# A change to a kernel

A Trainium2 kernel in Tile for eight cores. Each change is traced through the code before it is run; then its result is given, and at the end why.

## The reference

~~~python
import numpy as np
import jax
import jax.numpy as jnp
def _softmax(x, axis=-1):
    return jax.nn.softmax(x, axis=axis)
def _gelu(x):
    return jax.nn.gelu(x, approximate=True)
def _silu(x):
    return jax.nn.silu(x)
def _sigmoid(x):
    return jax.nn.sigmoid(x)
def _layernorm(x, axis=-1, eps=1e-05):
    m = jnp.mean(x, axis=axis, keepdims=True)
    v = jnp.var(x, axis=axis, keepdims=True)
    return (x - m) / jnp.sqrt(v + eps)
def _scatter_add(tgt, idx, src, axis=0):
    return tgt.at[idx].add(src)
def _segment_sum(src, seg, n):
    return jax.ops.segment_sum(src, seg, n)
kernel_name = 'mk_adaln_d1_jaxref_r4_a2eb44'
def setup_float32(seed: int=0):
    np.random.seed(seed)
    _w = jnp.asarray
    def _L0_attn_setup():
        import jax, jax.numpy as jnp
        import numpy as np
        D_MODEL = 256
        N_HEADS = 16
        HEAD_DIM = D_MODEL // N_HEADS
        LORA_RANK = 16
        LORA_SCALING = 1.0 / LORA_RANK
        def lora_linear(x, w, a, b):
            return x @ w.T + LORA_SCALING * (x @ a.T @ b.T)
        key = jax.random.key(0)
        ks = jax.random.split(key, 14)
        B, S = (4, 512)
        def w(k, shape, scale=0.02):
            return jax.random.normal(k, shape, dtype=jnp.float32) * scale
        inp = {'x': jax.random.normal(ks[0], (B, S, D_MODEL), dtype=jnp.float32), 'wq': w(ks[1], (D_MODEL, D_MODEL)), 'aq': w(ks[2], (LORA_RANK, D_MODEL)), 'bq': w(ks[3], (D_MODEL, LORA_RANK)), 'wk': w(ks[4], (D_MODEL, D_MODEL)), 'ak': w(ks[5], (LORA_RANK, D_MODEL)), 'bk': w(ks[6], (D_MODEL, LORA_RANK)), 'wv': w(ks[7], (D_MODEL, D_MODEL)), 'av': w(ks[8], (LORA_RANK, D_MODEL)), 'bv': w(ks[9], (D_MODEL, LORA_RANK)), 'wo': w(ks[10], (D_MODEL, D_MODEL)), 'ao': w(ks[11], (LORA_RANK, D_MODEL)), 'bo': w(ks[12], (D_MODEL, LORA_RANK))}
        return inp
    _L0_attn_in = _L0_attn_setup()
    def _L0_ffn_setup():
        import jax, jax.numpy as jnp
        import numpy as np
        TOP_K = 2
        key = jax.random.key(0)
        ks = jax.random.split(key, 7)
        B_, S, D, F, E, R = (2, 512, 256, 1024, 4, 4)
        x = jax.random.normal(ks[0], (B_, S, D), dtype=jnp.float32)
        Wg = jax.random.normal(ks[1], (E, D), dtype=jnp.float32) * (1.0 / np.sqrt(D))
        bg = jnp.zeros((E,), dtype=jnp.float32)
        Wi = jax.random.normal(ks[2], (F, D), dtype=jnp.float32) * (1.0 / np.sqrt(D))
        Wo = jax.random.normal(ks[3], (D, F), dtype=jnp.float32) * (1.0 / np.sqrt(F))
        A = jax.random.normal(ks[4], (E, R, D), dtype=jnp.float32) * (1.0 / np.sqrt(D))
        Bm = jax.random.normal(ks[5], (E, F, R), dtype=jnp.float32) * 0.01
        return {'x': x, 'Wg': Wg, 'bg': bg, 'Wi': Wi, 'Wo': Wo, 'A': A, 'B': Bm}
    _L0_ffn_in = _L0_ffn_setup()
    _L0_c = _w((lambda *s: np.random.randn(*s).astype(np.float32) * 0.05)(8, 256))
    _L0_wmod = _w((lambda *s: np.random.randn(*s).astype(np.float32) * 0.05)(256, 6 * 256) * 256 ** (-0.5))
    _d = {'L0_attn_x': _L0_attn_in['x'], 'L0_attn_wq': _L0_attn_in['wq'], 'L0_attn_aq': _L0_attn_in['aq'], 'L0_attn_bq': _L0_attn_in['bq'], 'L0_attn_wk': _L0_attn_in['wk'], 'L0_attn_ak': _L0_attn_in['ak'], 'L0_attn_bk': _L0_attn_in['bk'], 'L0_attn_wv': _L0_attn_in['wv'], 'L0_attn_av': _L0_attn_in['av'], 'L0_attn_bv': _L0_attn_in['bv'], 'L0_attn_wo': _L0_attn_in['wo'], 'L0_attn_ao': _L0_attn_in['ao'], 'L0_attn_bo': _L0_attn_in['bo'], 'L0_ffn_Wg': _L0_ffn_in['Wg'], 'L0_ffn_bg': _L0_ffn_in['bg'], 'L0_ffn_Wi': _L0_ffn_in['Wi'], 'L0_ffn_Wo': _L0_ffn_in['Wo'], 'L0_ffn_A': _L0_ffn_in['A'], 'L0_ffn_B': _L0_ffn_in['B'], 'L0_c': _L0_c, 'L0_wmod': _L0_wmod}
    _x0 = _d['L0_attn_x']
    _d['L0_attn_x'] = jax.random.normal(jax.random.fold_in(jax.random.key(0), 1), (8, 1024, 256), dtype=_x0.dtype)
    del _x0
    return _d
def reference_float32(L0_attn_x, L0_attn_wq, L0_attn_aq, L0_attn_bq, L0_attn_wk, L0_attn_ak, L0_attn_bk, L0_attn_wv, L0_attn_av, L0_attn_bv, L0_attn_wo, L0_attn_ao, L0_attn_bo, L0_ffn_Wg, L0_ffn_bg, L0_ffn_Wi, L0_ffn_Wo, L0_ffn_A, L0_ffn_B, L0_c, L0_wmod):
    def _L0_attn_ref(x, wq, aq, bq, wk, ak, bk, wv, av, bv, wo, ao, bo):
        import jax, jax.numpy as jnp
        import numpy as np
        D_MODEL = 256
        N_HEADS = 16
        HEAD_DIM = D_MODEL // N_HEADS
        LORA_RANK = 16
        LORA_SCALING = 1.0 / LORA_RANK
        def lora_linear(x, w, a, b):
            return x @ w.T + LORA_SCALING * (x @ a.T @ b.T)
        B, S, _ = x.shape
        def split_heads(t):
            return t.reshape(B, S, N_HEADS, HEAD_DIM).transpose(0, 2, 1, 3)
        q = split_heads(lora_linear(x, wq, aq, bq))
        k = split_heads(lora_linear(x, wk, ak, bk))
        v = split_heads(lora_linear(x, wv, av, bv))
        scores = jnp.einsum('bhqd,bhkd->bhqk', q, k) / jnp.sqrt(jnp.float32(HEAD_DIM))
        causal = jnp.tril(jnp.ones((S, S), dtype=bool))
        scores = jnp.where(causal, scores, -jnp.inf)
        attn = jax.nn.softmax(scores, axis=-1)
        ctx = jnp.einsum('bhqk,bhkd->bhqd', attn, v)
        ctx = ctx.transpose(0, 2, 1, 3).reshape(B, S, D_MODEL)
        return lora_linear(ctx, wo, ao, bo)
    def _L0_ffn_ref(x, Wg, bg, Wi, Wo, A, B):
        import jax, jax.numpy as jnp
        import numpy as np
        TOP_K = 2
        E = Wg.shape[0]
        logits = jnp.einsum('bsd,ed->bse', x, Wg) + bg
        scores = jax.nn.softmax(logits, axis=-1)
        topv, topi = jax.lax.top_k(scores, TOP_K)
        w = jnp.sum(jax.nn.one_hot(topi, E, dtype=x.dtype) * topv[..., None], axis=-2)
        base = jnp.einsum('bsd,fd->bsf', x, Wi)
        lora_low = jnp.einsum('bsd,erd->bser', x, A)
        lora = jnp.einsum('bser,efr->bsef', lora_low, B)
        h = jax.nn.relu(base[:, :, None, :] + lora)
        expert_out = jnp.einsum('bsef,df->bsed', h, Wo)
        out = jnp.einsum('bse,bsed->bsd', w, expert_out)
        return out
    x = L0_attn_x
    mod = (_silu(L0_c) @ L0_wmod).reshape(L0_c.shape[0], 6, 1, -1)
    sa, ca, ga, sb, cb, gb = (mod[:, 0], mod[:, 1], mod[:, 2], mod[:, 3], mod[:, 4], mod[:, 5])
    ga = (2 * (ga >= 0) - 1) * jnp.maximum(jnp.abs(ga), 0.25)
    gb = (2 * (gb >= 0) - 1) * jnp.maximum(jnp.abs(gb), 0.25)
    h = _layernorm(x, axis=-1) * (1 + ca) + sa
    x = x + ga * _L0_attn_ref(h, L0_attn_wq, L0_attn_aq, L0_attn_bq, L0_attn_wk, L0_attn_ak, L0_attn_bk, L0_attn_wv, L0_attn_av, L0_attn_bv, L0_attn_wo, L0_attn_ao, L0_attn_bo)
    h = _layernorm(x, axis=-1) * (1 + cb) + sb
    x = x + gb * _L0_ffn_ref(h, L0_ffn_Wg, L0_ffn_bg, L0_ffn_Wi, L0_ffn_Wo, L0_ffn_A, L0_ffn_B)
    return x
_drawn_inputs = setup_float32
def setup_float32(seed=0):
    import zlib
    import numpy as np
    out = dict(_drawn_inputs(seed))
    spreads = {'L0_ffn_bg': (0.0, 0.8)}
    factors = {'L0_attn_wq': 8.0,
     'L0_attn_aq': 8.0,
     'L0_attn_bq': 8.0,
     'L0_attn_wk': 8.0,
     'L0_attn_ak': 8.0,
     'L0_attn_bk': 8.0,
     'L0_attn_wv': 8.0,
     'L0_attn_av': 8.0,
     'L0_attn_bv': 8.0,
     'L0_attn_wo': 8.0,
     'L0_attn_ao': 8.0,
     'L0_attn_bo': 8.0,
     'L0_ffn_Wg': 3.341,
     'L0_ffn_A': 8.0,
     'L0_ffn_B': 8.0}
    for name, (base, spread) in spreads.items():
        noise = np.random.default_rng([zlib.crc32(name.encode()), seed]).standard_normal(out[name].shape)
        drawn = base * np.exp(spread * noise) if base else spread * noise
        out[name] = jnp.asarray(drawn.astype(out[name].dtype))
    for name, factor in factors.items():
        out[name] = (out[name] * factor).astype(out[name].dtype)
    return out
def setup_inputs():
    return {k: jnp.asarray(v).astype(jnp.bfloat16) for k, v in setup_float32(0).items()}
def reference(**inputs):
    out = reference_float32(**{k: v.astype(jnp.float32) for k, v in inputs.items()})
    return jax.tree.map(lambda v: v.astype(jnp.bfloat16), out)
~~~

## The kernel

This version passes the check below. Parts that the changes do not touch are left out, as marked.

~~~python
import concourse.bass as bass
from concourse import mybir
BF = mybir.dt.bfloat16
F32 = mybir.dt.float32
ALU = mybir.AluOpType
AF = mybir.ActivationFunctionType
AX = mybir.AxisListType
PSUM = bass.MemoryType.PSUM
CW = 256
ORDER = (1, 2, 0, 3)
FIN = [(2, 3), (4, 5), (0, 1), (6,), (7,)]
SHIFT = 24.0
HIGH = 100.0
LOW = 46.0
LAG = 2
def input_shard_spec():
    b = ("core_a", "core_b", "hbm")
    return {"L0_attn_x": (b, None, None), "L0_c": (b, None)}
def kernel(tc, ins, outs):
    nc = tc.nc
    out = outs[0]
    x = ins["L0_attn_x"]
    ctxs = []
    def pool(*a, **k):
        p = tc.tile_pool(*a, **k)
        ctxs.append(p)
        return p.__enter__()
    cst = pool(name="cst", bufs=1)
# ... lines 29 to 34 left out
    def width(o):
        n = 1
        for d in o.shape[1:]:
            n *= d
        return n
    def mm(o, **k):
        pe_cols[0] += width(o)
        return nc.tensor.matmul(o, **k)
    def tr(o, i, idn):
        pe_cols[0] += width(o)
        return nc.tensor.transpose(o, i, idn)
    xs = big.tile([128, 8, 256], BF, name="xs")
    def ldx(a, b):
        nc.sync.dma_start(out=xs[:, a:b, :], in_=x[:, a * 128:b * 128].rearrange("o (t p) d -> p (o t) d", p=128))
    c2 = cst.tile([2, 128], BF, name="c2")
    wmod = big.tile([128, 2, 1536], BF, name="wmod")
    wsrc = ins["L0_wmod"].rearrange("(k p) n -> p k n", p=128)
    wraw = {n: big.tile([128, 2, 256], BF, name="w" + n) for n in "qkvo"}
    Aall = cst.tile([128, 256], BF, name="Aall")
    Ball = cst.tile([128, 2, 4, 32], BF, name="Ball")
    warm = cst.tile([1, 8], F32, name="warm")
    ones = cst.tile([128, 512], BF, name="ones")
    ident = cst.tile([128, 128], BF, name="ident")
    zer = cst.tile([128, 240], BF, name="zer")
# ... lines 59 to 63 left out
    nc.gpsimd.affine_select(out=ident[:], in_=ones[:, 0:128], compare_op=ALU.is_equal, fill=0.0, base=0,
                            pattern=[[-1, 128]], channel_multiplier=1)
    def lda(n, eng):
        i = "qkvo".index(n)
        eng.dma_start(out=Aall[32 * i:32 * i + 16, :], in_=ins["L0_attn_a" + n][:, :])
    def ldb(n, eng):
        i = "qkvo".index(n)
        eng.dma_start(out=Ball[:, :, i, 0:16], in_=ins["L0_attn_b" + n].rearrange("(t p) r -> p t r", p=128))
    def ldw(n):
        nc.sync.dma_start(out=wraw[n][:], in_=ins["L0_attn_w" + n].rearrange("(t p) d -> p t d", p=128))
# ... lines 74 to 92 left out
    WiS = big.tile([128, 8, 256], BF, name="WiS")
    nc.sync.dma_start(out=WiS[:], in_=ins["L0_ffn_Wi"].rearrange("(p j) d -> p j d", j=8))
    WoS = big.tile([128, 2, 1024], BF, name="WoS")
    nc.sync.dma_start(out=WoS[:], in_=ins["L0_ffn_Wo"].rearrange("(t p) f -> p t f", p=128))
    GA = cst.tile([128, 256], BF, name="GA")
    nc.gpsimd.memset(GA[:], 0.0)
    nc.sync.dma_start(out=GA[0:4, :], in_=ins["L0_ffn_Wg"][:, :])
    nc.sync.dma_start(out=GA[4:20, :], in_=ins["L0_ffn_A"].rearrange("e r d -> (e r) d"))
    Bf = cst.tile([128, 4, 8, 4], BF, name="Bf")
    nc.sync.dma_start(out=Bf[:], in_=ins["L0_ffn_B"].rearrange("e (p j) r -> p e j r", j=8))
    bgb = cst.tile([128, 4], BF, name="bgb")
    nc.sync.dma_start(out=bgb[:], in_=ins["L0_ffn_bg"][:].partition_broadcast(128))
    pj = cst.tile([128, 4], F32, name="pj")
    pmask = cst.tile([128, 2], F32, name="pmask")
    nc.gpsimd.memset(pj[:], 1.0)
    nc.gpsimd.affine_select(out=pj[:], in_=pj[:], pattern=[[-32, 4]], compare_op=ALU.is_ge, fill=0.0, base=0,
                            channel_multiplier=1)
    nc.gpsimd.affine_select(out=pj[:], in_=pj[:], pattern=[[32, 4]], compare_op=ALU.is_ge, fill=0.0, base=15,
                            channel_multiplier=-1)
    nc.vector.tensor_reduce(pmask[:, 0:1], pj[:], AX.X, ALU.add)
    nc.vector.tensor_scalar(pmask[:, 1:2], pmask[:, 0:1], -1.0, 1.0, ALU.mult, ALU.add)
    inj = cst.tile([128, 2], F32, name="inj")
    ij = cst.tile([128, 2, 4], F32, name="ij")
    nc.gpsimd.memset(ij[:], 1.0)
    nc.gpsimd.affine_select(out=ij[:], in_=ij[:], pattern=[[16, 2], [-32, 4]], compare_op=ALU.is_equal, fill=0.0, base=-16,
                            channel_multiplier=1)
    nc.vector.tensor_reduce(inj[:], ij[:], AX.X, ALU.add)
    injq = cst.tile([128, 2], F32, name="injq")
    nc.vector.tensor_scalar(injq[:], inj[:], -4.0 * SHIFT, None, ALU.mult)
    notinj = cst.tile([128, 2], F32, name="notinj")
    nc.vector.tensor_scalar(notinj[:], inj[:], -1.0, 1.0, ALU.mult, ALU.add)
    bo = cst.tile([128, 2, 16], BF, name="bo")
    nc.gpsimd.memset(bo[:], 1.0)
    nc.gpsimd.affine_select(out=bo[:], in_=bo[:], pattern=[[128, 2], [-16, 16]], compare_op=ALU.is_ge, fill=0.0, base=0,
                            channel_multiplier=1)
    nc.gpsimd.affine_select(out=bo[:], in_=bo[:], pattern=[[-128, 2], [16, 16]], compare_op=ALU.is_ge, fill=0.0, base=15,
                            channel_multiplier=-1)
    neg = cst.tile([128, 128], BF, name="neg")
    nc.gpsimd.memset(neg[:], -1e30)
    nc.gpsimd.affine_select(out=neg[:], in_=neg[:], pattern=[[1, 128]], compare_op=ALU.is_ge, fill=0.0, base=-1,
                            channel_multiplier=-1)
    mn = cst.tile([128, 2, 2, 128], BF, name="mn")
    nc.gpsimd.memset(mn[:], 0.0)
    thr = cst.tile([128, 4, 4], F32, name="thr")
    nc.vector.memset(thr[:], 1.2e-38)
    for e in range(1, 4):
        nc.vector.memset(thr[:, e, 0:e], 0.0)
    mhalf = cst.tile([128, 2], F32, name="mhalf")
    nc.vector.memset(mhalf[:], -0.5)
    Vc = [big.tile([128, 2, 16, 17], BF, name=f"V{c}") for c in range(4)]
    lo_t = [cst.tile([128, len(f), 128], BF, name=f"lo{i}") for i, f in enumerate(FIN)]
    Bp2 = [cst.tile([128, 8, 128], BF, name=f"Bp2{i}") for i in range(2)]
    sT = cst.tile([128, 2, 2], BF, name="sT")
    def mk_silu():
        th = cst.tile([2, 128], F32, name="th")
        nc.scalar.activation(th[:], c2[:], AF.Tanh, scale=0.5)
        sl = cst.tile([2, 128], F32, name="sl")
        nc.vector.scalar_tensor_tensor(sl[:], th[:], 1.0, c2[:], ALU.add, ALU.mult)
        sl2 = cst.tile([2, 2, 128], BF, name="sl2")
        nc.vector.tensor_scalar(sl2[:, 0, :], sl[:], 0.5, None, ALU.mult)
        nc.vector.scalar_tensor_tensor(sl2[:, 1, :], sl[:], 0.5, sl2[:, 0, :], ALU.mult, ALU.subtract)
        sT_ps = ps_a.tile([128, 4], BF, name="sT_ps", tag="a")
        for hl in range(2):
            tr(sT_ps[:, 2 * hl:2 * hl + 2], sl2[:, hl, :], ident[0:2, 0:2])
        nc.vector.tensor_copy(sT[:], sT_ps[:].rearrange("p (a b) -> p a b", a=2))
    modc = cst.tile([128, 8], F32, name="modc")
    def mod_cols(first, col0):
        ps = ps_a.tile([128, 4], F32, name="modps", tag="a")
        for jj in range(2):
            for dt in range(2):
                for k in range(2):
                    for hl in range(2):
                        mm(ps[:, 2 * jj + dt:2 * jj + dt + 1],
                                         lhsT=wmod[:, k, (first + jj) * 256 + dt * 128:(first + jj) * 256 + dt * 128 + 128],
                                         rhs=sT[:, hl, k:k + 1], start=(k + hl == 0), stop=(k + hl == 2))
        nc.vector.tensor_copy(modc[:, col0:col0 + 2], ps[:, 0:2])
        nc.vector.tensor_scalar(modc[:, col0 + 2:col0 + 4], ps[:, 2:4], 1.0, None, ALU.add)
    hT = big.tile([128, 2, 1024], BF, name="hT")
    h2T = big.tile([128, 2, 1024], BF, name="h2T")
    x2 = big.tile([128, 8, 256], F32, name="x2")
    def ln_stats(src, ts):
        n = len(ts)
        mv = wk_.tile([128, 2, 2], F32, name="mv", bufs=4)
        for i, t in enumerate(ts):
            st = wk_.tile([128, 6], F32, name="st", bufs=4)
            nc.vector.bn_stats(st[:], src[:, t, :])
            nc.vector.bn_aggr(mv[:, i, :], st[:])
        ve = wk_.tile([128, 2], F32, name="ve", bufs=4)
        nc.gpsimd.tensor_scalar(ve[:, 0:n], mv[:, 0:n, 1], 1.0, 1e-5, ALU.mult, ALU.add)
        rs = wk_.tile([128, 2], F32, name="rs", bufs=4)
        nc.gpsimd.tensor_tensor(rs[:, 0:n], ve[:, 0:n], mhalf[:, 0:n], ALU.pow)
        return mv, rs
    def ln_norm(src, ts, mv, rs):
        xn = wk_.tile([128, 2, 256], BF, name="xn", bufs=4)
        for i, t in enumerate(ts):
            nc.vector.tensor_scalar(xn[:, i, :], src[:, t, :], mv[:, i, 0:1], rs[:, i:i + 1], ALU.subtract, ALU.mult)
        return xn
    def ln_tr(xn, ts, dst, mcol, act=False):
        n = len(ts)
        if act:
            pst = [ps_a.tile([128, 256], BF, name="lnps", tag="a") for _ in range(2)]
        else:
            ps = ps_a.tile([128, 2, 256], BF, name="lnps", tag="a")
            pst = [ps[:, dt] for dt in range(2)]
        for dt in range(2):
            for i in range(n):
                tr(pst[dt][:, i * 128:(i + 1) * 128], xn[:, i, dt * 128:(dt + 1) * 128], ident[:])
        for dt in range(2):
            sc, bi = modc[:, mcol + 2 + dt:mcol + 3 + dt], modc[:, mcol + dt:mcol + dt + 1]
            o = dst[:, dt, ts[0] * 128:(ts[-1] + 1) * 128]
            if act and dt == 1:
                nc.scalar.activation(o, pst[dt][:, 0:128 * n], AF.Identity, scale=sc, bias=bi)
            else:
                nc.vector.tensor_scalar(o, pst[dt][:, 0:128 * n], sc, bi, ALU.mult, ALU.add)
    Bt = cst.tile([128, 256], BF, name="Bt")
    WT = {}
    def mk_bt(lo, hi):
        bt_ps = ps_a.tile([128, 256], BF, name="bt_ps", tag="a")
        for ot in range(2):
            tr(bt_ps[lo:hi, ot * 128:(ot + 1) * 128],
                                Ball[:, ot, lo // 32:hi // 32].rearrange("p a b -> p (a b)"), ident[:])
        nc.scalar.mul(Bt[lo:hi], bt_ps[lo:hi], 1.0 / 16.0)
    def mkw(n):
        i = "qkvo".index(n)
        ps = ps_a.tile([128, 2, 256], F32, name="wps", tag="a")
        for dt in range(2):
            for ot in range(2):
                mm(ps[:, dt, ot * 128:(ot + 1) * 128], lhsT=wraw[n][:, ot, dt * 128:(dt + 1) * 128],
                                 rhs=ident[:], start=(dt + ot == 0), stop=False)
        for dt in range(2):
            mm(ps[:, dt, :], lhsT=Aall[32 * i:32 * i + 16, dt * 128:(dt + 1) * 128],
                             rhs=Bt[32 * i:32 * i + 16, :], start=False, stop=(dt == 1))
        WT[n] = big.tile([128, 2, 256], BF, name="WT" + n)
        return ps
    kX01 = [big.tile([128, 2, 512], BF, name=f"kX01{i}") for i in range(2)]
    kXc = {c: [big.tile([128, 2, 256], BF, name=f"kX{c}{i}") for i in range(2)] for c in (2, 3)}
    qXc = [[big.tile([128, 2, 256], BF, name=f"qX{c}{i}") for i in range(2)] for c in range(4)]
    def kx(par, kb):
        if kb < 4:
            return kX01[par][:, :, kb * 128:(kb + 1) * 128]
        return kXc[kb // 2][par][:, :, (kb % 2) * 128:(kb % 2 + 1) * 128]
    def qx(par, t):
        return qXc[t // 2][par][:, :, (t % 2) * 128:(t % 2 + 1) * 128]
    def proj_mm(p, n, mt, cols):
        for k in range(2):
            mm(p, lhsT=WT[n][:, k, mt * 128:(mt + 1) * 128], rhs=hT[:, k, cols], start=(k == 0), stop=(k == 1))
    def proj_v(c, act=False):
        p = ps_a.tile([128, 2, 256], F32, name="vp", tag="a")
        for mt in range(2):
            for k in range(2):
                mm(p[:, mt, :], lhsT=hT[:, k, c * CW + mt * 128:c * CW + (mt + 1) * 128],
                   rhs=WT["v"][:, k, :], start=(k == 0), stop=(k == 1))
        o, i = Vc[c][:, :, :, 0:16], p[:].rearrange("p t (h d) -> p t h d", d=16)
        if act:
            nc.scalar.copy(o, i)
        else:
            nc.vector.tensor_copy(o, i)
    def split(dst, src, ic):
        for par in range(2):
            nc.vector.tensor_scalar(dst[par][:], src[:], pmask[:, par:par + 1], ic[:, par:par + 1], ALU.mult, ALU.add)
    def proj_f(n, c):
        p = ps_a.tile([128, 2, 256], F32, name=n + "p", tag="a")
        for mt in range(2):
            proj_mm(p[:, mt, :], n, mt, slice(c * CW, (c + 1) * CW))
        f = wk_.tile([128, 2, 256], BF, name=n + "f")
        nc.vector.tensor_copy(f[:], p[:])
        return f
    def g_exact(t):
        mx = wk_.tile([128, 4, 4], F32, name="mx")
        for kb in [t] + list(range(t)):
            for jp in (0, 2):
                ps = [ps_a.tile([128, 4, 128], F32, name="Sn", tag="a") for _ in range(2)]
                if kb == t:
                    for p in ps:
                        mm(p[:], lhsT=ident[:], rhs=neg[:].unsqueeze(1).to_broadcast([128, 4, 128]), start=True, stop=False,
                           skip_group_check=True)
                for mt in range(2):
                    for par in range(2):
                        for j in (jp, jp + 1):
                            r = slice(32 * j, 32 * j + 32)
                            nc.tensor.matmul(ps[j - jp][:, 2 * mt + par, :], lhsT=qx(par, t)[r, mt, :],
                                             rhs=kx(par, kb)[r, mt, :], start=(kb != t), stop=True, skip_group_check=True)
                for j in (jp, jp + 1):
                    if kb == t:
                        nc.vector.tensor_reduce(mx[:, j, :], ps[j - jp][:], AX.X, ALU.max)
                    else:
                        m2 = wk_.tile([128, 4], F32, name="m2")
                        nc.vector.tensor_reduce(m2[:], ps[j - jp][:], AX.X, ALU.max)
                        nc.vector.tensor_tensor(mx[:, j, :], mx[:, j, :], m2[:], ALU.max)
                yield
        set_nat(mx)
        yield
        set_rows(t, ps_a.tile([128, 2, 2, 128], BF, name="mnT", tag="a"))
        yield
    def set_nat(mx):
        for par in range(2):
            o = mn[:, par].rearrange("p m (j r) -> p m j r", r=32)[:, :, :, 16 * (1 - par)]
            nc.vector.tensor_scalar(o, mx[:].rearrange("p j (m r) -> p m j r", r=2)[:, :, :, par], 4.0 * SHIFT, -1.0,
                                    ALU.add, ALU.mult)
    def set_rows(t, ps):
        for par in range(2):
            for mt in range(2):
                tr(ps[:, par, mt, :], mn[:, par, mt, :], ident[:])
        for par in range(2):
            nc.vector.scalar_tensor_tensor(qx(par, t), qx(par, t), notinj[:, par:par + 1], ps[:, par], ALU.mult, ALU.add)
    def exact_fallback(t, banks):
        mx = wk_.tile([128, 4, 4], F32, name="mx")
        n = (t + 1) * 128
        for j in range(4):
            r = slice(32 * j, 32 * j + 32)
            for i in range(4):
                mt, par = divmod(i, 2)
                for b, k0 in enumerate(range(0, n, 512)):
                    ps, k1 = banks[b], min(n, k0 + 512)
                    for s0, tl in ((0, kX01), (512, kXc[2]), (768, kXc[3])):
                        a, e = max(k0, s0), min(k1, s0 + tl[0].shape[2])
                        if a < e:
                            nc.tensor.matmul(ps[:, a - k0:e - k0], lhsT=qx(par, t)[r, mt, :], rhs=tl[par][r, mt, a - s0:e - s0],
                                             start=True, stop=(e < n), skip_group_check=True)
                    if k1 == n:
                        nc.tensor.matmul(ps[:, n - 128 - k0:n - k0], lhsT=ident[:], rhs=neg[:], start=False, stop=True,
                                         skip_group_check=True)
                    if b == 0:
                        nc.vector.tensor_reduce(mx[:, j, i:i + 1], ps[:, 0:k1 - k0], AX.X, ALU.max)
                    else:
                        m2 = wk_.tile([128, 4], F32, name="m2")
                        nc.vector.tensor_reduce(m2[:, 0:1], ps[:, 0:k1 - k0], AX.X, ALU.max)
                        nc.vector.tensor_tensor(mx[:, j, i:i + 1], mx[:, j, i:i + 1], m2[:, 0:1], ALU.max)
        set_nat(mx)
        set_rows(t, banks[2])
    kmx = cst.tile([16, 1], F32, name="kmx")
    kbs = cst.tile([16, 1], F32, name="kbs")
    flg = {c: cst.tile([1, 1], mybir.dt.int32, name=f"flg{c}") for c in (1, 2, 3)}
    def flag(c, qm):
        kc = wk_.tile([16, 1], F32, name="kc")
        nc.vector.scalar_tensor_tensor(kc[:], kmx[:], 1.0 / (16.0 * HIGH * HIGH), kbs[:], ALU.mult, ALU.max)
        vi = wk_.tile([16, 1], BF, name="vi")
        nc.vector.tensor_scalar(vi[:], qm, kc[:], 1.0, ALU.mult, ALU.is_ge)
        return vi
    def flag_mm(c, vi):
        ps = ps_a.tile([1, 1], F32, name="vps", tag="a")
        mm(ps[:], lhsT=vi[:], rhs=ones[0:16, 0:1], start=True, stop=True)
        nc.vector.tensor_copy(flg[c][:], ps[:])
    def guard(c):
        rv = nc.values_load(flg[c][0:1, 0:1], min_val=0, max_val=16)
        banks = [ps_a.tile([128, 512], F32, name="Sn", tag="a") for _ in range(2)]
        banks.append(ps_a.tile([128, 2, 2, 128], BF, name="mnT", tag="a"))
        with tc.If(rv > 0):
            for t in (2 * c, 2 * c + 1):
                exact_fallback(t, banks)
    def g_proj(c):
        ts = (2 * c, 2 * c + 1)
        mv, rs = ln_stats(xs, ts)
        yield
        yield
        xn = ln_norm(xs, ts, mv, rs)
        yield
        ln_tr(xn, ts, hT, 0)
        yield
        kf = proj_f("k", c)
        sk = wk_.tile([128, 2, 256], BF, name="sk")
        nc.gpsimd.tensor_tensor(sk[:], kf[:], kf[:], ALU.mult)
        yield
        split(kXc[c], kf, inj)
        qf = proj_f("q", c)
        sq = wk_.tile([128, 2, 256], BF, name="sq")
        nc.gpsimd.tensor_tensor(sq[:], qf[:], qf[:], ALU.mult)
        yield
        split(qXc[c], qf, injq)
        proj_v(c)
        yield
        yield
        ps = ps_a.tile([16, 2, 256], F32, name="nps", tag="a")
        for i, f in enumerate((sk, sq)):
            for mt in range(2):
                mm(ps[:, i, :], lhsT=bo[:, mt, :], rhs=f[:, mt, :], start=(mt == 0), stop=(mt == 1))
        nm = wk_.tile([16, 2], F32, name="nm")
        nc.vector.tensor_reduce(nm[:], ps[:], AX.X, ALU.max)
        nc.vector.tensor_tensor(kmx[:], kmx[:], nm[:, 0:1], ALU.max)
        vi = flag(c, nm[:, 1:2])
        yield
        yield
        flag_mm(c, vi)
        yield
        yield
    quads = []
    for c in ORDER:
        for t in (2 * c, 2 * c + 1):
            order = [t] + list(range(t))
            for n, kb in enumerate(order):
                quads.append((t, kb, n == 0, n == len(order) - 1))
    Sx, Px, cns, cxs = {}, {}, {}, [None]
    def q_scores(u):
        t, kb, first, last = quads[u]
        Sx[u] = [ps_a.tile([128, 2, 2, 128], F32, name="S", tag="a") for _ in range(4)]
        for jp in (0, 2):
            for mt in range(2):
                for par in range(2):
                    for j in (jp, jp + 1):
                        r = slice(32 * j, 32 * j + 32)
                        nc.tensor.matmul(Sx[u][j][:, mt, par, :], lhsT=kx(par, kb)[r, mt, :],
                                         rhs=qx(par, t)[r, mt, :], start=True, stop=True)
    def q_exp(u):
        t, kb, first, last = quads[u]
        S = Sx.pop(u)
        Px[u] = []
        for j in range(4):
            P = pp.tile([128, 4, 128], BF, name="P")
            Px[u].append(P)
            nc.scalar.activation(P[:], S[j][:].rearrange("p m r q -> p (m r) q"), AF.Exp, scale=0.25)
            if kb == t:
                nc.gpsimd.affine_select(out=P[:], in_=P[:], pattern=[[0, 4], [1, 128]],
                                        compare_op=ALU.is_ge, fill=0.0, base=0, channel_multiplier=-1)
    def q_pv(u):
        t, kb, first, last = quads[u]
        Ps = Px.pop(u)
        if first:
            cxs[0] = ps_c.tile([128, 512], F32, name="cx")
        cx = cxs[0][:, 0:272].rearrange("p (j m r e) -> p j m r e", j=4, m=2, r=2)
        for j in range(4):
            for m in range(2):
                for par in range(2):
                    i = 2 * m + par
                    nc.tensor.matmul(cx[:, j, m, par, :], lhsT=Ps[j][:, i, :], rhs=Vc[kb // 2][:, kb % 2, 8 * m + 2 * j + par, :],
                                     start=(first and j + i == 0), stop=(last and j + i == 6), skip_group_check=True)
        if last:
            rc = wk_.tile([128, 4, 2, 2], F32, name="rc")
            nc.vector.reciprocal(rc[:], cx[:, :, :, :, 16])
            cn = cns[t] = wk_.tile([128, 2, 4, 2, 16], BF, name="cn", bufs=4)
            for m in range(2):
                nc.vector.tensor_tensor(cn[:, m], cx[:, :, m, :, 0:16],
                                        rc[:, :, m].unsqueeze(3).to_broadcast([128, 4, 2, 16]), ALU.mult)
            for i, f in enumerate(FIN):
                if f[-1] == t:
                    gens.append(g_finish(i))
    gsb = cst.tile([128, 2, 256], F32, name="gsb")
    WiT = big.tile([128, 2, 8, 128], BF, name="WiT")
    WoT = big.tile([128, 8, 256], BF, name="WoT")
    GAT = cst.tile([128, 2, 20], BF, name="GAT")
    BT = [big.tile([128, 8, 128], BF, name=f"BT{i}") for i in range(2)]
# ... lines 433 to 435 left out
    def g_prep():
        mod_cols(3, 4)
        srep = cst.tile([128, 2, 2, 128], BF, name="srep")
        nc.gpsimd.tensor_copy(srep[:], sT[:].unsqueeze(3).to_broadcast([128, 2, 2, 128]))
        yield
        yield
        graw = cst.tile([128, 512], F32, name="graw")
        for i, j in enumerate((2, 5)):
            gp = ps_a.tile([128, 256], F32, name="gp", tag="a")
            for k in range(2):
                for hl in range(2):
                    mm(gp[:], lhsT=srep[:, hl, k, :], rhs=wmod[:, k, j * 256:(j + 1) * 256],
                       start=(k + hl == 0), stop=(k + hl == 2))
            nc.vector.tensor_copy(graw[:, i * 256:(i + 1) * 256], gp[:])
            yield
        gm = cst.tile([128, 512], F32, name="gm")
        sg = cst.tile([128, 512], F32, name="sg")
        nc.vector.tensor_scalar(sg[:], graw[:], 0.0, 2.0, ALU.is_ge, ALU.mult)
        nc.vector.scalar_tensor_tensor(gm[:], graw[:], -1.0, graw[:], ALU.mult, ALU.max)
        nc.vector.tensor_scalar(gm[:], gm[:], 0.25, None, ALU.max)
        nc.vector.scalar_tensor_tensor(gsb[:].rearrange("p a b -> p (a b)"), sg[:], -1.0, gm[:], ALU.add, ALU.mult)
        yield
        ps = mkw("o")
        nc.vector.tensor_tensor(WT["o"][:], ps[:], gsb[:, 0:1, :].to_broadcast([128, 2, 256]), ALU.mult)
        done.add("out")
        yield
        for k in range(2):
            ps = ps_a.tile([128, 8, 128], BF, name="wips", tag="a")
            for j in range(8):
                tr(ps[:, j, :], WiS[:, j, k * 128:(k + 1) * 128], ident[:])
            nc.vector.tensor_copy(WiT[:, k], ps[:])
            yield
        ps = ps_a.tile([128, 2, 128], BF, name="gaps", tag="a")
        for k in range(2):
            tr(ps[:, k, :], GA[:, k * 128:(k + 1) * 128], ident[:])
        nc.vector.tensor_copy(GAT[:], ps[:, :, 0:20])
        Bs = Bf[:].rearrange("p e j r -> p j e r")
        v4 = lambda i, o0: Bp2[i][:, :, o0:o0 + 16].rearrange("p j (e r) -> p j e r", r=4)
        nc.gpsimd.tensor_copy(v4(0, 0), Bs)
        nc.gpsimd.tensor_copy(v4(1, 16), Bs)
        nc.gpsimd.tensor_scalar(v4(1, 0), Bs, -1.0, None, ALU.mult)
        yield
        for jh in range(2):
            ps = ps_a.tile([128, 4, 256], BF, name="wops", tag="a")
            for j in range(4):
                for t in range(2):
                    src = WoS[:, t, :].rearrange("p (q j) -> p j q", j=8)[:, jh * 4 + j, :]
                    tr(ps[:, j, t * 128:(t + 1) * 128], src, ident[:])
            nc.vector.tensor_tensor(WoT[:, jh * 4:(jh + 1) * 4, :], ps[:], gsb[:, 1:2, :].to_broadcast([128, 4, 256]), ALU.mult)
            yield
        for i in range(2):
            ps = ps_a.tile([128, 8, 128], BF, name="btps", tag="a")
            for j in range(8):
                tr(ps[:, j, :], Bp2[i][:, j, :], ident[:])
            nc.vector.tensor_copy(BT[i][:], ps[:])
            yield
        done.add("ffn")
    every = [big.tile([128, 8, 256 * len(f)], BF, name=f"ev{i}") for i, f in enumerate(FIN)]
    obs = [big.tile([128, len(f), 256], BF, name=f"ob{i}") for i, f in enumerate(FIN)]
    def dummy(n, w=512):
        d = ps_a.tile([128, 512], F32, name="warmup", tag="a")
        for _ in range(n):
            mm(d[:, 0:w], lhsT=ones[:, 0:128], rhs=ones[:, 0:w], start=True, stop=True)
    def g_finish(fi):
        ts = FIN[fi]
        n = len(ts)
        W = 128 * n
# ... lines 503 to 510 left out
        cT = wk_.tile([128, 2, 256], BF, name="cT")
        ps2 = ps_a.tile([128, 2, 2, 128], BF, name="cps2", tag="a")
        for i, t in enumerate(ts):
            for k in range(2):
                tr(ps2[:, k, i, :], cns[t][:, k].rearrange("p j r d -> p (j r d)"), ident[:])
        nc.vector.tensor_copy(cT[:, :, 0:W], ps2[:, :, 0:n].rearrange("p k t q -> p k (t q)"))
        if tail:
            dummy(2)
        yield
        op = ps_a.tile([128, 2, 256], F32, name="op", tag="a")
# ... lines 521 to 538 left out
        rp = ps_a.tile([128, 2, 20], F32, name="rp", tag="a")
# ... lines 540 to 544 left out
        def f_base(ps, b):
            for f in range(nf):
                for k in range(2):
                    mm(ps[:, f, :], lhsT=WiT[:, k, nf * b + f, :], rhs=h2T[:, k, hs],
                                     start=(f + k == 0), stop=False)
        def f_lora(ps, b, s):
            for f in range(nf):
                mm(ps[:, f, :], lhsT=BT[s][:, nf * b + f, :], rhs=lT[:, 0:W], start=False,
                                 stop=(f == nf - 1), skip_group_check=(s == 1))
        if tail:
            St = [ps_a.tile([128, nf, W], F32, name="Sf", tag="a") for _ in range(2)]
# ... lines 556 to 559 left out
        R = wk_.tile([128, 2, 20], F32, name="R", bufs=3)
        L = wk_.tile([128, 2, 4], F32, name="L")
# ... lines 562 to 564 left out
        D = wk_.tile([128, 2, 4, 4], F32, name="D")
        nc.vector.tensor_tensor(D[:, 0:n], Ln.unsqueeze(2).to_broadcast([128, n, 4, 4]),
                                Ln.unsqueeze(3).to_broadcast([128, n, 4, 4]), ALU.subtract)
        m1 = wk_.tile([128, 2], F32, name="m1")
        nc.vector.tensor_reduce(m1[:, 0:n], Ln, AX.X, ALU.max)
        nc.vector.tensor_tensor(D[:, 0:n], D[:, 0:n], thr[:].unsqueeze(1).to_broadcast([128, n, 4, 4]), ALU.is_ge)
        d = wk_.tile([128, 2, 4], F32, name="d")
        nc.vector.tensor_tensor(d[:, 0:n], Ln, m1[:, 0:n].unsqueeze(2).to_broadcast(sh), ALU.subtract)
        rank = wk_.tile([128, 2, 4], F32, name="rank")
        nc.vector.tensor_reduce(rank[:, 0:n], D[:, 0:n], AX.X, ALU.add)
        ex = wk_.tile([128, 2, 2, 4], F32, name="ex")
# ... lines 576 to 587 left out
        lps = ps_a.tile([128, 2, 128], BF, name="lps", tag="a")
        for i in range(n):
            tr(lps[:, i, :], lo[:, i, :], ident[:])
        lT = wk_.tile([128, 256], BF, name="lT")
        nc.vector.tensor_copy(lT[:, 0:W], lps[:, 0:n].rearrange("p t q -> p (t q)"))
        nc.vector.scalar_tensor_tensor(ex[:, 1, 0:n], rank[:, 0:n], 1.0, ex[:, 0, 0:n], ALU.is_equal, ALU.mult)
        zr = wk_.tile([128, 2, 2], F32, name="zr", bufs=3)
        nc.vector.tensor_reduce(zr[:, :, 0:n], ex[:, :, 0:n], AX.X, ALU.add)
        w = wk_.tile([128, 2, 2], F32, name="w", bufs=3)
# ... lines 597 to 599 left out
        else:
            rrep = wk_.tile([128, 2, 128], BF, name="rrep")
# ... lines 602 to 604 left out
            rb_ps = ps_a.tile([128, 256], F32, name="rb_ps", tag="a")
            for i in range(n):
                mm(rb_ps[:, i * 128:(i + 1) * 128], lhsT=rrep[:, i, :], rhs=ident[:], start=True, stop=True)
            rb = wk_.tile([128, 256], BF, name="rb")
            nc.vector.tensor_copy(rb[:, 0:W], rb_ps[:, 0:W])
            rbb = rb[:, 0:W].unsqueeze(1).to_broadcast([128, nf, W])
        rr = [wk_.tile([128, 8, W], BF, name=f"rr{s}{n}") for s in range(2)]
        if not tail:
# ... lines 613 to 616 left out
            for b in range(8 // nf):
                while half[0]:
                    yield
                ps = ps_a.tile([128, nf, W], F32, name="fps", tag="a")
# ... lines 621 to 630 left out
            po = ps_a.tile([128, 2, 256], F32, name="po", tag="a")
# ... lines 632 to 640 left out
        else:
# ... lines 642 to 649 left out
            for i in range(n):
                pos = []
                for s in range(2):
                    po = ps_a.tile([128, 256], F32, name="po", tag="a")
# ... lines 654 to 657 left out
                tm = wk_.tile([128, 256], F32, name="tm")
# ... lines 659 to 662 left out
    E = mybir.EngineType
    with tc.collective(replica_groups=[list(range(8))], shared_outs=[e[:] for e in every], sems=len(FIN)) as cc:
        with tc.manual_schedule(engines={E.PE, E.Activation, E.DVE, E.Pool}):
# ... lines 666 to 681 left out
            pst = [ps_a.tile([128, 512], BF, name="lnps", tag="a") for _ in range(2)]
# ... lines 683 to 689 left out
            hs_ps = ps_a.tile([128, 2], F32, name="hs_ps", tag="a")
# ... lines 691 to 694 left out
            kp = [ps_a.tile([128, 512], F32, name="kp", tag="a") for _ in range(2)]
            for mt in range(2):
                proj_mm(kp[mt][:], "k", mt, slice(0, 512))
            qp = [ps_a.tile([128, 256], F32, name="qp", tag="a") for _ in range(2)]
            for mt in range(2):
                proj_mm(qp[mt][:], "q", mt, slice(256, 512))
            sk0 = cst.tile([128, 2, 512], BF, name="sk0")
            sq0 = cst.tile([128, 2, 256], BF, name="sq0")
            hb = cst.tile([128, 2], F32, name="hb")
            nc.vector.scalar_tensor_tensor(hb[:], hs_ps[:], 1.0 / 256.0, modc[:, 2:4], ALU.mult, ALU.mult)
            hbb = cst.tile([128, 2], BF, name="hbb")
# ... lines 706 to 709 left out
            kb_ps = ps_a.tile([128, 2], F32, name="kb_ps", tag="a")
            for mt in range(2):
                for k in range(2):
                    mm(kb_ps[:, mt:mt + 1], lhsT=WT["k"][:, k, mt * 128:(mt + 1) * 128], rhs=hbb[:, k:k + 1],
                       start=(k == 0), stop=(k == 1))
            skb = cst.tile([128, 2], BF, name="skb")
            nc.scalar.activation(skb[:], kb_ps[:], AF.Square)
            nps = ps_a.tile([16, 512], F32, name="nps", tag="a")
            for mt in range(2):
                mm(nps[:], lhsT=bo[:, mt, :], rhs=sk0[:, mt, :], start=(mt == 0), stop=(mt == 1))
            npq = ps_a.tile([16, 257], F32, name="npq", tag="a")
            for mt in range(2):
                mm(npq[:, 0:256], lhsT=bo[:, mt, :], rhs=sq0[:, mt, :], start=(mt == 0), stop=(mt == 1))
            for mt in range(2):
                mm(npq[:, 256:257], lhsT=bo[:, mt, :], rhs=skb[:, mt:mt + 1], start=(mt == 0), stop=(mt == 1))
            for par in range(2):
                nc.scalar.activation(kX01[par][:, 1, :], kp[1][:], AF.Identity, scale=pmask[:, par:par + 1],
                                     bias=inj[:, par:par + 1])
            nc.vector.tensor_reduce(kmx[:], nps[:], AX.X, ALU.max)
            qm = cst.tile([16, 1], F32, name="qm")
            nc.vector.tensor_reduce(qm[:], npq[:, 0:256], AX.X, ALU.max)
            nc.vector.tensor_scalar(kbs[:], npq[:, 256:257], 1.0 / (16.0 * LOW * LOW), None, ALU.mult)
            vi = flag(1, qm[:])
            for par in range(2):
                nc.vector.tensor_scalar(kX01[par][:, 0, :], kp[0][:], pmask[:, par:par + 1], inj[:, par:par + 1],
                                        ALU.mult, ALU.add)
                nc.scalar.activation(qXc[1][par][:, 1, :], qp[1][:], AF.Identity, scale=pmask[:, par:par + 1],
                                     bias=injq[:, par:par + 1])
                if par == 0:
                    flag_mm(1, vi)
            for par in range(2):
                nc.vector.tensor_scalar(qXc[1][par][:, 0, :], qp[0][:], pmask[:, par:par + 1], injq[:, par:par + 1],
                                        ALU.mult, ALU.add)
            psv = mkw("v")
            nc.scalar.copy(WT["v"][:], psv[:])
            dummy(2)
            guard(1)
# ... lines 747 to 753 left out
            for c in range(4):
                nc.gpsimd.memset(Vc[c][:, :, :, 16:17], 1.0)
            dummy(2)
            q_scores(2)
            for i in range(2):
                nc.gpsimd.memset(Bp2[i][:], 0.0)
            for i in range(len(FIN)):
                nc.gpsimd.memset(lo_t[i][:], 0.0)
            def phase():
                for e in list(gens):
                    try:
                        next(e)
                    except StopIteration:
                        gens.remove(e)
            def g_zero():
                qf = proj_f("q", 0)
                yield
                yield
                split(qXc[0], qf, injq)
                for t in (0, 1):
                    yield from g_exact(t)
            pjg = {2: g_proj(2), 0: g_zero(), 3: g_proj(3)}
            gens += [pjg[2], g_prep()]
            first_q = {c: min(i for i, q in enumerate(quads) if q[0] // 2 == c) for c in ORDER}
            PAD = 1900
            for u in range(2, len(quads) + LAG):
                pe_cols[0] = 0
                if u < len(quads):
                    q_exp(u)
                phase()
                for c in ORDER[1:]:
# ... lines 785 to 799 left out
                while u < len(quads) and pe_cols[0] < PAD and not quads[u - LAG][3]:
                    mm(cxs[0][:, 272:512], lhsT=ones[:, 0:128], rhs=zer[:], start=False, stop=False, skip_group_check=True)
            while gens:
                phase()
# ... lines 804 to 808 left out
    for p in reversed(ctxs):
        p.__exit__(None, None, None)
~~~

## The check

Each version is built for the chip and then run in the instruction-level simulator with its race detector on. The run must end, and the outputs must be finite and agree with the reference within bounds. A version can fail by a data race, a semaphore race, a deadlock, NaN or inf, wrong values, a read of memory that it has not written, or a refusal by the build. The simulator fills memory that was never written with NaN and refuses most reads of bytes that still belong to an earlier tile. Tile gives a tile its slot at its first write; tiles of one tag take their slots in the order in which the code first writes them, while other ready work may be reordered; a deadlock over slots is found when the kernel is built.

## Change 1, to the kernel above

~~~diff
--- before.py
+++ after.py
@@ -131,6 +131,10 @@
     nc.gpsimd.memset(neg[:], -1e30)
     nc.gpsimd.affine_select(out=neg[:], in_=neg[:], pattern=[[1, 128]], compare_op=ALU.is_ge, fill=0.0, base=-1,
                             channel_multiplier=-1)
+    negT = cst.tile([128, 128], BF, name="negT")
+    nc.gpsimd.memset(negT[:], -1e30)
+    nc.gpsimd.affine_select(out=negT[:], in_=negT[:], pattern=[[-1, 128]], compare_op=ALU.is_ge, fill=0.0, base=-1,
+                            channel_multiplier=1)
     mn = cst.tile([128, 2, 2, 128], BF, name="mn")
     nc.gpsimd.memset(mn[:], 0.0)
     thr = cst.tile([128, 4, 4], F32, name="thr")
@@ -247,9 +251,9 @@
             nc.scalar.copy(o, i)
         else:
             nc.vector.tensor_copy(o, i)
-    def split(dst, src, ic):
+    def split(dst, src, ic, eng):
         for par in range(2):
-            nc.vector.tensor_scalar(dst[par][:], src[:], pmask[:, par:par + 1], ic[:, par:par + 1], ALU.mult, ALU.add)
+            eng.tensor_scalar(dst[par][:], src[:], pmask[:, par:par + 1], ic[:, par:par + 1], ALU.mult, ALU.add)
     def proj_f(n, c):
         p = ps_a.tile([128, 2, 256], F32, name=n + "p", tag="a")
         for mt in range(2):
@@ -353,12 +357,12 @@
         sk = wk_.tile([128, 2, 256], BF, name="sk")
         nc.gpsimd.tensor_tensor(sk[:], kf[:], kf[:], ALU.mult)
         yield
-        split(kXc[c], kf, inj)
+        split(kXc[c], kf, inj, nc.vector)
         qf = proj_f("q", c)
         sq = wk_.tile([128, 2, 256], BF, name="sq")
         nc.gpsimd.tensor_tensor(sq[:], qf[:], qf[:], ALU.mult)
         yield
-        split(qXc[c], qf, injq)
+        split(qXc[c], qf, injq, nc.gpsimd)
         proj_v(c)
         yield
         yield
@@ -391,7 +395,11 @@
                     for j in (jp, jp + 1):
                         r = slice(32 * j, 32 * j + 32)
                         nc.tensor.matmul(Sx[u][j][:, mt, par, :], lhsT=kx(par, kb)[r, mt, :],
-                                         rhs=qx(par, t)[r, mt, :], start=True, stop=True)
+                                         rhs=qx(par, t)[r, mt, :], start=True, stop=(kb != t), skip_group_check=True)
+        if kb == t:
+            for j in range(4):
+                mm(Sx[u][j][:].rearrange("p m r q -> p (m r) q"), lhsT=ident[:],
+                   rhs=negT[:].unsqueeze(1).to_broadcast([128, 4, 128]), start=False, stop=True, skip_group_check=True)
     def q_exp(u):
         t, kb, first, last = quads[u]
         S = Sx.pop(u)
@@ -400,9 +408,6 @@
             P = pp.tile([128, 4, 128], BF, name="P")
             Px[u].append(P)
             nc.scalar.activation(P[:], S[j][:].rearrange("p m r q -> p (m r) q"), AF.Exp, scale=0.25)
-            if kb == t:
-                nc.gpsimd.affine_select(out=P[:], in_=P[:], pattern=[[0, 4], [1, 128]],
-                                        compare_op=ALU.is_ge, fill=0.0, base=0, channel_multiplier=-1)
     def q_pv(u):
         t, kb, first, last = quads[u]
         Ps = Px.pop(u)
@@ -446,15 +451,20 @@
                 for hl in range(2):
                     mm(gp[:], lhsT=srep[:, hl, k, :], rhs=wmod[:, k, j * 256:(j + 1) * 256],
                        start=(k + hl == 0), stop=(k + hl == 2))
-            nc.vector.tensor_copy(graw[:, i * 256:(i + 1) * 256], gp[:])
-            yield
+            nc.scalar.copy(graw[:, i * 256:(i + 1) * 256], gp[:])
+            yield
+        yield
         gm = cst.tile([128, 512], F32, name="gm")
         sg = cst.tile([128, 512], F32, name="sg")
-        nc.vector.tensor_scalar(sg[:], graw[:], 0.0, 2.0, ALU.is_ge, ALU.mult)
-        nc.vector.scalar_tensor_tensor(gm[:], graw[:], -1.0, graw[:], ALU.mult, ALU.max)
-        nc.vector.tensor_scalar(gm[:], gm[:], 0.25, None, ALU.max)
-        nc.vector.scalar_tensor_tensor(gsb[:].rearrange("p a b -> p (a b)"), sg[:], -1.0, gm[:], ALU.add, ALU.mult)
-        yield
+        ga_ = gsb[:].rearrange("p a b -> p (a b)")
+        nc.gpsimd.tensor_scalar(gm[:], graw[:], 0.25, None, ALU.max)
+        nc.gpsimd.tensor_scalar(sg[:], graw[:], 0.0, None, ALU.is_ge)
+        nc.gpsimd.tensor_scalar(ga_, graw[:], -0.25, None, ALU.min)
+        nc.gpsimd.tensor_tensor(gm[:], gm[:], ga_, ALU.subtract)
+        nc.gpsimd.tensor_tensor(gm[:], gm[:], sg[:], ALU.mult)
+        nc.gpsimd.tensor_tensor(ga_, ga_, gm[:], ALU.add)
+        for _ in range(4):
+            yield
         ps = mkw("o")
         nc.vector.tensor_tensor(WT["o"][:], ps[:], gsb[:, 0:1, :].to_broadcast([128, 2, 256]), ALU.mult)
         done.add("out")
@@ -769,7 +779,7 @@
                 qf = proj_f("q", 0)
                 yield
                 yield
-                split(qXc[0], qf, injq)
+                split(qXc[0], qf, injq, nc.gpsimd)
                 for t in (0, 1):
                     yield from g_exact(t)
             pjg = {2: g_proj(2), 0: g_zero(), 3: g_proj(3)}
~~~

### Trace

1. The diff, in order.
 - `negT`: new [128,128] BF constant in `cst`, made by a Pool memset and an `affine_select`.
 - `split`: takes an engine. `kXc` stays on VectorE; `qXc` in `g_proj` and in `g_zero` goes to Pool.
 - `q_scores`: scores get `stop=(kb != t)`. On a diagonal block, four extra matmuls (`lhsT=ident`, `rhs=negT` broadcast to 512 columns, `start=False`) write the four `S` banks, tag "a".
 - `q_exp`: the Pool `affine_select` on `P` is removed.
 - `g_prep`: the `gp` evacuation moves to ScalarE, the gate arithmetic to Pool with new formulas, and the yields change.

2. `negT` contents. Is the mask oriented for `S`? The select value is `-1 + p - q`, and -1e30 stays where it is >= 0, so where p > q; elsewhere the fill is 0.0. `S` has `lhsT=kx`, so partitions are keys and columns are queries. Key > query is masked. The removed select kept `P` where q - p >= 0, which is the same set. Orientation closes. The tile costs 256 bytes per partition, which is small growth.

3. `negT` operands. `rhs` is 128 partitions of BF, with a broadcast step of 0 over 4 and 128 elements, giving 512 columns. The output is `Sx[u][j]` viewed as [128, 4, 128] F32, 512 × 4 = 2048 bytes, one bank. `g_exact` has the same form with `neg`. Since -1e30 is finite, the off-diagonal products of the identity are zeros, not NaN. The operands are legal.

4. The accumulation itself. Do the mask matmuls add to the scores? Take the first diagonal quad, u=0: `ORDER` starts with c=1, so t=2, kb=2. For bank j=0 the loops `for mt`, `for par` issue, in order:
 - (mt,par)=(0,0), columns 0-127, `start=True`;
 - (0,1), columns 128-255, `start=True`;
 - (1,0), columns 256-383, `start=True`;
 - (1,1), columns 384-511, `start=True`.
 
 The Trainium skill's PSUM page states that a first-in-group matmul clears the written bits of the whole 2 KiB bank on the quadrants it writes, not just of its own columns. Each output has M=128, so all four quadrants are involved.

5. The bits by hand for that bank. After the first matmul: columns 0-127 set. After the second: all cleared, then 128-255 set. After the third: only 256-383 set. After the fourth: only 384-511 set. Data in columns 0-383 is intact, but its bits are clear. While nothing accumulated onto these tiles this was harmless; the old version relied on data alone.

6. The mask matmul then runs with `start=False` over columns 0-511. Where the bit is clear it overwrites: columns 0-383 become 0 where key <= query and -1e30 elsewhere, and the scores are gone. Where the bit is set, columns 384-511, it adds, and the result is right. Could `skip_group_check=True` change this? It names a check, while the flags `start=True`/`start=False` are what the instruction carries. The same bank is treated differently in `g_exact`: the mask goes first with `start=True` over all 512 columns, and scores follow with `start=(kb != t)`, false on the diagonal, so every score adds. `mkw` also sets start only at `dt + ot == 0`. The order here is reversed and each score has its own start.

7. Other trips. For j=1, 2, 3 the bank sequence is identical, `Sx[u][j]` being four separate tiles. A middle quad, t=5, kb=5, behaves the same. The last query block, t=7, has kb=7 as its first block: the same loss. Off-diagonal quads take no mask and are untouched. So three of the four (mt,par) groups, 12 of 16 heads, lose the diagonal block's scores in every t.

8. Does the loss stay finite? `exp(0.25 * 0)` = 1 on allowed keys and `exp(-2.5e29)` = 0 on masked ones. The diagonal key always gives 1, so the sum in column 16 of `cx` is at least 1 and `reciprocal` is finite. No NaN arises here.

9. Is the difference large? For t=0 the only block is the diagonal, so those heads become a uniform causal mean. Weights are scaled by 8 (0.16 × sqrt(256) ≈ 2.6 per q or k element before LoRA), so true scores are far from equal. In chunks where the injected row subtracts only `4.0 * SHIFT`, off-diagonal terms carry a factor of e^-24 against a diagonal of 1, so earlier keys likely vanish. The gate is at least 0.25 in magnitude, so the error reaches the output.

10. Removed Pool select. `P` is now written by ScalarE alone and read by `q_pv`; that dependency remains Tile's. PE writes of row tiles and then of the full array target one bank; matmuls start and complete in program order by the Trainium skill, so mask after scores holds. Only the accumulate state fails.

11. `split` on Pool. `src` is `qf`, an SBUF tile already evacuated by VectorE; `dst`, `pmask` and `injq` are SBUF. No PSUM operand reaches Pool. `qx` readers, the scores and `set_rows`, are ordered by Tile dependencies.

12. Gates. `graw` is written by `nc.scalar.copy` from PSUM, legal for ScalarE. For g >= 0: `gm` = max(g,0.25) - min(g,-0.25) with sg=1, plus min(g,-0.25), gives max(g,0.25). For g < 0, sg=0 leaves min(g,-0.25). This equals the reference, up to rounding. All six operations use SBUF, and each rewrites its own elements in place. `gsb` is full before `mkw("o")`'s product reads it, through a Tile dependency.

13. Could slots lock up first? The mask adds no tile of tag "a". The `gp` release moves to ScalarE, behind `q_exp(u)`, whose `S` tiles are already written by earlier PE instructions; no cycle shows. The full slot count and lines 785 to 799 are left out, and so are parts of `exact_fallback`'s context, so nothing more is claimed.

14. Weighing. The lost scores occur on every schedule, from the first diagonal quad, since PE order is fixed. No build rule in the printed lines refuses the form, and the values stay finite. The forecast is wrong values: attention in 12 of 16 heads replaced by flat weights on each diagonal block.

Verdict before the run: it gives wrong values (chance of passing: 4 in 100).

### Result

The version gave wrong values.

~~~text
AssertionError: relative error 6.539310e-01 > 2e-2
assert 0.6539309976760967 < 0.02
~~~

## Trying a fix

Steps 5 and 6 found it: the four `start=True` scores leave written bits on one column group per bank, so `negT` overwrites the rest; hence relative error 0.6539309976760967 against 0.02. The repair must keep all bits until the mask adds: one start per bank.

~~~diff
--- before.py
+++ after.py
@@ -396,5 +396,5 @@
                         r = slice(32 * j, 32 * j + 32)
                         nc.tensor.matmul(Sx[u][j][:, mt, par, :], lhsT=kx(par, kb)[r, mt, :],
-                                         rhs=qx(par, t)[r, mt, :], start=True, stop=(kb != t), skip_group_check=True)
+                                         rhs=qx(par, t)[r, mt, :], start=(mt + par == 0), stop=(kb != t), skip_group_check=True)
         if kb == t:
             for j in range(4):
~~~

The first score of each bank clears its bits; the other three find clear bits on disjoint columns, overwrite stale data and set theirs. The mask then adds over all 512 columns. `mkw` and `q_pv` already rely on one start per bank. Instruction order and slots do not change. The remaining risk is a second wrong value, in the Pool gates or the Pool `split`, hidden by the first; their arithmetic holds on paper, so passing is likely. Chance of passing: 91 in 100.

The patched version passed the check.

The run confirms the cause for the failing values: one start per bank was the only change, and the version then passed, though it was not run on a chip. The patch cures the fault. It gives up no part of the change. Off the diagonal the single start was not needed, since nothing accumulates there. Masking first in each bank, as `g_exact` does, would be another place to mend.

## Why change 1 failed

The deciding rule is from the Trainium skill's PSUM page: a matmul with `start=True` clears the written bits of the whole bank in the quadrants it writes and leaves the data. Before the change nothing accumulated onto the scores, and `P` was masked on Pool, so the cleared bits did no harm. A chip would be harmed too: the page describes measured trn2 silicon, which raises no error.

The trace in hindsight. The forecast of wrong values was right, and steps 4 to 6 decided it. One clause is false: step 12 says that each of the six gate operations rewrites its own elements in place, but the first three write `gm`, `sg` and `ga_` from `graw`, and only the last three work in place; the gate values it derives still hold. The failure was a finite relative error, as step 8 expected, and the version built and ran, which settles step 13's doubt over slots. Step 7's reach over every t agrees with the size of the error, though the message names no head or block. Step 9's estimate that earlier keys vanish was not run separately. The patched version passed with the Pool `split`, the gate arithmetic and the removed select left as the change made them, so no second fault showed there.

To carry over. When a matmul that accumulates is added after several matmuls that each start a group in different columns of one PSUM bank, replay the written bits per bank and quadrant: only the last start's columns will add, the rest are overwritten.
